# A change to a kernel

A Trainium2 kernel in raw Bass. Each change is traced through the code before it is run; then its result is given, and at the end why.

## The inputs

From the reference program:

~~~python
kernel_name = 'mk_adj_ffn_d2_adj_r2_713ed9'
~~~

The reference program's inputs, by name, type and shape:

~~~text
x: float32 [2048, 128]
adj: int32 [2048, 2048]
L0_gnn_W_gcn: float32 [127, 127]
L0_gnn_W_att: float32 [128, 128]
L0_gnn_a_att: float32 [256, 1]
L0_ffn_weight: float32 [128, 128]
L0_ffn_bias: float32 [128]
L1_gnn_W: float32 [128, 128]
L1_gnn_a: float32 [256, 1]
L1_ffn_Wq_pk: float32 [128, 1024]
L1_ffn_pk_keys: float32 [2, 128, 8, 64]
L1_ffn_Wq: float32 [128, 1024]
L1_ffn_keys_table: float32 [131072, 128]
L1_ffn_values_table: float32 [131072, 128]
L1_ffn_Wo: float32 [1024, 128]
~~~

## The kernel

This version passes the check below. Parts that the changes do not touch are left out, as marked.

~~~python
from contextlib import ExitStack
import concourse.bass as bass
from concourse import mybir
F32 = mybir.dt.float32
BF16 = mybir.dt.bfloat16
I32 = mybir.dt.int32
U32 = mybir.dt.uint32
ALU = mybir.AluOpType
ACT = mybir.ActivationFunctionType
X = mybir.AxisListType.X
P = 128
N = 2048
T = N // P
D = 128
G = 4
GT = T // G
GC = N // G
HEADS = 8
NKEY = 128
TOPK = 16
DK = D // 2
NKV = NKEY * NKEY
QSCALE = float(D) ** -0.5
LN_EPS = 1e-5
MASK_FILL = -9e15
CAUSAL_FILL = -1e30
LOWEST = -3.0e38
ARC_MIN = 1.0 + 1e-7
ARC_ROOT = 4.8828128e-4
NORM2_MIN = 1e-30
MIN_NORM = 1e-15
LNS_EPS = 1e-8
ALPHA = 0.2
RING = 4
QUARTERS = 4
QK = TOPK // QUARTERS
AHEAD = 4
ROWS = 2 * RING
ROW_SLOTS = (3, 6)
OUT_BANKS = ((0, 1, 5, 6), (1, 5, 6))
TURN_BANKS = (2, 3, 4)
GROUPS = [(0, 2), (2, 6), (6, 10), (10, 14), (14, 16)]
GROUP_AT = {21: 0, 47: 1, 62: 2}
QUERY_AT = {22: 0, 33: 1, 48: 2, 57: 3}
SIM_AT = {23: 0, 34: 1, 49: 2, 58: 3}
ELU_AT = {12: 0, 43: 1, 59: 2}
NORM_AT = {17: 0, 44: 1, 60: 2}
ROWS_AT = {21: 0, 47: 1, 62: 2}
BEST_AT = {36: 0, 44: 1, 60: 2}
LATE = {8, 10, 11, 14}
EARLY_ELU_AT = {28: 0, 44: 1, 60: 2}
WIDE_BANKS = (1, 2, 3, 0)
ROW_BANKS = (4, 5, 0, 1)
STAIRS = [(0, 1, 16), (1, 1, 8), (2, 2, 5), (4, 4, 3), (8, 8, 1)]
NCAND = sum(n * w for _, n, w in STAIRS)
class Count:
    def __init__(self):
        self.n = 0
    def one(self):
        self.n += 1
        return 1
def build(nc, x_d, adj_d, wg_d, watt_d, aatt_d, wffn_d, bffn_d, wgat_d, agat_d, wpkq_d, pkk_d, table_d, wo_d, out_d):
    with ExitStack() as ctx:
        def sb(name, shape, dt=F32):
            return ctx.enter_context(nc.sbuf_tensor(name, shape, dt))
        def sem(name):
            return ctx.enter_context(nc.semaphore(name))
        ps = ctx.enter_context(nc.psum_tensor("ps", [P, 8, 512], F32))
# ... lines 69 to 71 left out
        ring = sb("ring", [P, RING, TOPK, 2 * D])
# ... lines 73 to 89 left out
        def prow_of(layer, t):
            s = t % ROW_SLOTS[layer]
            return prow[:, s, :] if s < 3 else stagedf[:, s - 3, :]
# ... lines 93 to 95 left out
        ident = sb("ident", [P, P])
# ... lines 97 to 120 left out
        wpkq = sb("wpkq", [P, 2 * D])
        keyd = sb("keyd", [P, 2 * NKEY])
        wo = sb("wo", [P, D])
# ... lines 124 to 127 left out
        pos = sb("pos", [P, 2, TOPK], U32)
        half = sb("half", [P, 2, 2, TOPK])
        cand = sb("cand", [P, 2, NCAND])
        candr = sb("candr", [P, NCAND])
        best = sb("best", [P, 2, TOPK])
        bpos = sb("bpos", [P, TOPK], U32)
        bposf = sb("bposf", [P, TOPK])
        pick = sb("pick", [P, TOPK, NCAND])
        rowf = sb("rowf", [P, TOPK])
        rows = sb("rows", [P, ROWS, TOPK], U32)
        nbest = sb("nbest", [P, 2])
        wexp = sb("wexp", [P, 2, TOPK])
        wsum = sb("wsum", [P, 2])
        wrec = sb("wrec", [P, 2])
        wgt = sb("wgt", [P, 4, TOPK])
        hoff = sb("hoff", [P, 1])
        fin = sb("fin", [P, 4, D])
        kv_ps, end_ps = ps[:, 1, 2 * D:4 * D], ps[:, 0, 0:2 * D]
        iota_ps = ps[:, 0, 2 * D:2 * D + NCAND]
        cand_ps = ps[:, 0, 2 * D + NCAND:2 * D + 2 * NCAND]
        ident_ps = ps[:, 0, 3 * D:4 * D]
        def diag(t):
            return stagedf[:, 1 + t % 2, :].rearrange("p (k n) -> p k n", k=TOPK)
# ... lines 151 to 165 left out
        rows_ready, tr_full, tr_sb = sem("rows_ready"), sem("tr_full"), sem("tr_sb")
        prep_sb = sem("prep_sb")
        abs_ready, sgn_full, sgn_sb = sem("abs_ready"), sem("sgn_full"), sem("sgn_sb")
        t_ready, wide_full, s2w_ok = sem("t_ready"), sem("wide_full"), sem("s2w_ok")
        p_ready, p_used, pt_full, pt_sb = sem("p_ready"), sem("p_used"), sem("pt_full"), sem("pt_sb")
        hp_full, hp_free, sums_ok = sem("hp_full"), sem("hp_free"), sem("sums_ok")
        h_full, h_sb, s2_full, s2_sb = sem("h_full"), sem("h_sb"), sem("s2_full"), sem("s2_sb")
        bank7_free, act_ln = sem("bank7_free"), sem("act_ln")
        head_in, head_used, wo_in, wo_used = sem("head_in"), sem("head_used"), sem("wo_in"), sem("wo_used")
        qp_full, qp_sb, sim_full, sim_sb, sim_free = sem("qp_full"), sem("qp_sb"), sem("sim_full"), sem("sim_sb"), sem("sim_free")
        best_ready, wexp_ready, rows_full = sem("best_ready"), sem("wexp_ready"), sem("rows_full")
        gathered = [[sem(f"gathered{i}_{q}") for q in range(QUARTERS)] for i in range(RING)]
        slot_free, last_in = sem("slot_free"), sem("last_in")
        diag_ready, sum_full = sem("diag_ready"), sem("sum_full")
        kv_full, kt_full, kt_sb = sem("kv_full"), sem("kt_full"), sem("kt_sb")
        s_full, nmax_full, prob_full = sem("s_full"), sem("nmax_full"), sem("prob_full")
        ot_full, ot_sb, proj_full, bank1_free = sem("ot_full"), sem("ot_sb"), sem("proj_full"), sem("bank1_free")
        out_ready, out_done = sem("out_ready"), sem("out_done")
        block = ctx.enter_context(nc.Block())
        @block.sync
        def _(sp):
            x_t = x_d.rearrange("(t p) d -> p t d", p=P)
            for g in range(G):
                sp.dma_start(xs[:, g * GT:(g + 1) * GT, :], x_t[:, g * GT:(g + 1) * GT, :]).then_inc(in_x[g], 16)
            sp.wait_ge(in_fold, 16 * 4)
            sp.wait_ge(in_w, 16 * 3)
            for t in range(T):
                if t >= 3:
                    sp.wait_ge(staged_free, t - 2)
                sp.dma_start(staged[:, t % 3, :], adj_d[t * P:(t + 1) * P, :]).then_inc(in_adj[t % 3], 16)
            def load_head(h):
                sp.dma_start(wpkq[:, :], wpkq_d[h]).then_inc(head_in, 16)
                sp.dma_start(keyd[0:DK, 0:NKEY], pkk_d[h, 0:DK, :]).then_inc(head_in, 16)
                sp.dma_start(keyd[DK:2 * DK, NKEY:2 * NKEY], pkk_d[h, DK:2 * DK, :]).then_inc(head_in, 16)
            sp.wait_ge(const_ok, 1)
            load_head(0)
            sp.dma_start(wo[:, :], wo_d[0]).then_inc(wo_in, 16)
            with sp.Fori(1, HEADS) as h:
                sp.wait_ge(head_used, 1)
                sp.sem_inc(head_used, -1)
                load_head(h)
                sp.wait_ge(wo_used, 1)
                sp.sem_inc(wo_used, -1)
                sp.dma_start(wo[:, :], wo_d[h]).then_inc(wo_in, 16)
            sp.wait_ge(out_ready, 1)
            o = out_d.rearrange("(t p) d -> p t d", p=P)
            sp.dma_start(o[:, 0:T - 3, :], xs[:, 0:T - 3, :]).then_inc(out_done, 16)
            sp.wait_ge(out_ready, 2)
            sp.dma_start(o[:, T - 3:T, :], xs[:, T - 3:T, :]).then_inc(out_done, 16)
            sp.wait_ge(out_done, 32)
        @block.gpsimd
        def _(pool):
            nc.gpsimd.memset(wg, 0.0).then_inc(wg_zero, 1)
            nc.gpsimd.memset(keyd[:, :], 0.0).then_inc(const_pool, 1)
            nc.gpsimd.memset(ident[:, :], 0.0).then_inc(const_pool, 1)
            nc.gpsimd.memset(causal[:, :], 0.0).then_inc(const_pool, 1)
            nc.gpsimd.memset(hoff[:, :], 0.0).then_inc(const_pool, 1)
            pool.wait_ge(const_pool, 4)
            nc.gpsimd.affine_select(out=ident[:, :], in_=ident[:, :], compare_op=ALU.not_equal, fill=1.0,
                                    base=0, pattern=[[-1, P]], channel_multiplier=1).then_inc(const_pool, 1)
            nc.gpsimd.affine_select(out=causal[:, :], in_=causal[:, :], compare_op=ALU.is_ge, fill=CAUSAL_FILL,
                                    base=0, pattern=[[-1, P]], channel_multiplier=1).then_inc(const_pool, 1)
            nc.gpsimd.iota(iota[:, :], pattern=[[1, NCAND]], base=0, channel_multiplier=0,
                           allow_small_or_imprecise_dtypes=True).then_inc(const_pool, 1)
            pool.wait_ge(const_pool, 7)
            pool.sem_inc(const_ok, 1)
            for g in range(G):
                pool.wait_ge(norm_ok, G + g + 1)
                part = xs[:, g * GT:(g + 1) * GT, :]
                nc.gpsimd.tensor_tensor(part, part, bffn[:, :].unsqueeze(1).to_broadcast([P, GT, D]), ALU.add).then_inc(bias_ok, 1)
            def gather(t):
                pool.wait_ge(rows_full, 1)
                pool.sem_inc(rows_full, -1)
                pool.wait_ge(slot_free, 1)
                pool.sem_inc(slot_free, -1)
                for k in range(TOPK):
                    nc.gpsimd.indirect_dma_start(
                        ring[:, t % RING, k, :], None, table_d,
                        bass.IndirectOffsetOnAxis(ap=rows[:, t % ROWS, k:k + 1], axis=0),
                    ).then_inc(last_in if t == T - 1 and k == TOPK - 1 else gathered[t % RING][k // QK], 16)
            with pool.Fori(0, HEADS):
                for t in range(T):
                    gather(t)
        @block.vector
        def _(dve):
            v = nc.vector
            c = Count()
            S = [sc[:, i, :] for i in range(24)]
            def bc(a, w):
                return a.unsqueeze(2).to_broadcast([P, T, w])
            def ask():
                dve.wait_ge(from_act, 1)
                dve.sem_inc(from_act, -1)
            def moments(lo, hi):
                for t in range(lo, hi):
                    v.bn_stats(stats[:, t, :], xs[:, t, :]).then_inc(dve_done, c.one())
# ... lines 262 to 368 left out
            def masked(layer, t):
                col = slice(t, t + 1)
                if layer == 0:
                    dve.wait_ge(in_adj[t % 3], 16 * (t // 3 + 1))
                    v.tensor_scalar(maskb[:, t, :], staged[:, t % 3, :], 0.0, MASK_FILL, ALU.is_le, ALU.mult).then_inc(dve_done, c.one())
                    dve.wait_ge(dve_done, c.n)
                    dve.sem_inc(staged_free, 1)
                    if t >= ROW_SLOTS[0]:
                        dve.wait_ge(p_used, 1)
                        dve.sem_inc(p_used, -1)
                    v.tensor_tensor_reduce(prow_of(0, t), s2b[:, :], maskb[:, t, :], 1.0, LOWEST,
                                           ALU.add, ALU.max, mrow[:, t:t + 1]).then_inc(dve_done, c.one())
                    dve.wait_ge(dve_done, c.n)
                    v.tensor_tensor(mq[:, col], mrow[:, col], s1[:, col], ALU.add).then_inc(dve_done, c.one())
                    dve.wait_ge(dve_done, c.n)
                    v.tensor_tensor(nb[:, col], s1[:, col], mq[:, col], ALU.subtract).then_inc(t_ready, 1)
                    return
                if t == 0:
                    lifted(0)
                at = c.n
                if t + 1 < T:
                    lifted(t + 1)
                dve.wait_ge(dve_done, at)
                row = prow_of(1, t)
                v.tensor_tensor_reduce(row, row, maskb[:, t, :], 1.0, LOWEST,
                                       ALU.add, ALU.max, mrow[:, col]).then_inc(dve_done, c.one())
                dve.wait_ge(dve_done, c.n)
                v.tensor_scalar(nb[:, col], mrow[:, col], -1.0, None, ALU.mult).then_inc(t_ready, 1)
                if t % RING == RING - 1:
                    dve.sem_inc(slot_free, 1)
# ... lines 399 to 412 left out
            def rows_done(layer):
                dve.wait_ge(p_used, ROW_SLOTS[layer])
                dve.sem_inc(p_used, -ROW_SLOTS[layer])
            def early_elu_in(g):
                cols = slice(g * GC, (g + 1) * GC)
                v.tensor_scalar(hT[:, cols], uf[:, cols], 0.0, None, ALU.min).then_inc(to_act, 1)
# ... lines 419 to 439 left out
            def elu_in(g):
                lo, hi = GROUPS[g]
                part = u[:, lo:hi, :]
                dve.wait_ge(sums_ok, hi)
                v.reciprocal(rinv[:, lo:hi], rsum[:, lo:hi]).then_inc(dve_done, c.one())
                dve.wait_ge(dve_done, c.n)
                v.tensor_tensor(part, part, rinv[:, lo:hi].unsqueeze(2).to_broadcast([P, hi - lo, D]), ALU.mult).then_inc(dve_done, c.one())
                dve.wait_ge(dve_done, c.n)
                v.tensor_scalar(fin[:, 0:hi - lo, :], part, 0.0, None, ALU.min).then_inc(to_act, 1)
            def elu_out(g):
                lo, hi = GROUPS[g]
                part = fin[:, 0:hi - lo, :]
                ask()
                v.scalar_tensor_tensor(part, part, -1.0, u[:, lo:hi, :], ALU.add, ALU.max).then_inc(dve_done, c.one())
                dve.wait_ge(dve_done, c.n)
                v.tensor_tensor(xs[:, lo:hi, :], xs[:, lo:hi, :], part, ALU.add).then_inc(dve_done, c.one())
                dve.wait_ge(dve_done, c.n)
                for t in range(lo, hi):
                    v.bn_stats(stats[:, t, :], xs[:, t, :]).then_inc(dve_done, c.one())
                dve.wait_ge(dve_done, c.n)
                for t in range(lo, hi):
                    v.bn_aggr(mv[:, t, :], stats[:, t, :]).then_inc(dve_done, c.one())
                dve.wait_ge(dve_done, c.n)
                v.tensor_scalar(S[0][:, lo:hi], mv[:, lo:hi, 1], LN_EPS, None, ALU.add).then_inc(to_act, 1)
            def normal(g):
                lo, hi = GROUPS[g]
                var, tmp, r = S[0][:, lo:hi], S[1][:, lo:hi], S[2][:, lo:hi]
                ask()
                v.tensor_tensor(tmp, var, r, ALU.mult).then_inc(dve_done, c.one())
                dve.wait_ge(dve_done, c.n)
                v.tensor_tensor(tmp, tmp, r, ALU.mult).then_inc(dve_done, c.one())
                dve.wait_ge(dve_done, c.n)
                v.tensor_scalar(tmp, tmp, -0.5, 1.5, ALU.mult, ALU.add).then_inc(dve_done, c.one())
                dve.wait_ge(dve_done, c.n)
                v.tensor_tensor(r, r, tmp, ALU.mult).then_inc(dve_done, c.one())
                dve.wait_ge(dve_done, c.n)
                v.scalar_tensor_tensor(S[3][:, lo:hi], mv[:, lo:hi, 0], -1.0, r, ALU.mult, ALU.mult).then_inc(to_act, 1)
# ... lines 477 to 557 left out
            def settle():
                dve.wait_ge(dve_done, c.n)
# ... lines 560 to 572 left out
            def find_second(t):
                for p in range(2):
                    v.max(half[:, p, 0, 8:16], simr[:, p, :])
# ... lines 576 to 596 left out
            def find_best_second(t):
                v.max(best[:, t % 2, 8:16], candr[:, :]).then_inc(best_ready, 1)
            def find_best_index(t):
                v.tensor_copy(bposf[:, 0:8], bpos[:, 0:8])
                v.max_index(bpos[:, 8:16], best[:, t % 2, 8:16], candr[:, :])
            def look_up_1(t):
                v.tensor_copy(bposf[:, 8:16], bpos[:, 8:16])
            def look_up_2(t):
                v.tensor_tensor(pick[:, :, :], bposf[:, :].unsqueeze(2).to_broadcast([P, TOPK, NCAND]),
                                iota_ps.unsqueeze(1).to_broadcast([P, TOPK, NCAND]), ALU.is_equal)
            def look_up_3(t):
                v.tensor_tensor(pick[:, :, :], pick[:, :, :],
                                cand_ps.unsqueeze(1).to_broadcast([P, TOPK, NCAND]), ALU.mult)
            def look_up_4(t):
                v.tensor_reduce(rowf[:, :], pick[:, :, :], X, ALU.add)
            def look_up_5(t):
                v.tensor_copy(rows[:, t % ROWS, :], rowf[:, :]).then_inc(rows_full, 1)
            def weigh_1(t):
                dve.wait_ge(wexp_ready, 1)
                dve.sem_inc(wexp_ready, -1)
                v.reciprocal(wrec[:, t % 2:t % 2 + 1], wsum[:, t % 2:t % 2 + 1])
            def weigh_2(t):
                v.tensor_scalar(wgt[:, t % 4, :], wexp[:, t % 2, :], wrec[:, t % 2:t % 2 + 1], None, ALU.mult)
            def spread(t):
                v.tensor_tensor(diag(t), ident_ps.unsqueeze(1).to_broadcast([P, TOPK, P]),
                                wgt[:, t % 4, :].unsqueeze(2).to_broadcast([P, TOPK, P]), ALU.mult).then_inc(diag_ready, 1)
            def score_max(t):
                dve.wait_ge(s_full, 1)
# ... lines 625 to 637 left out
            def find_halves(t):
                find_start(t)
                if t == 0:
                    v.tensor_copy(iota_ps, iota[:, :])
                    v.tensor_copy(ident_ps, ident[:, :])
                v.drain()
                for f in (find_replace, find_second, find_index):
                    f(t)
                    v.drain()
            def find_all(t):
                for f in (find_rows, find_pairs, find_best, find_best_replace, find_best_second,
                          find_best_index, look_up_1, look_up_2, look_up_3, look_up_4):
                    f(t)
                    v.drain()
                look_up_5(t)
            def step(t, first, last):
                a = (t + AHEAD) % T
                begun = not (first and t == 0)
                find = begun and not (last and t >= T - AHEAD)
                out = not (first and t < 2)
                weigh = begun and not (last and t >= T - AHEAD + 1)
                if t == T - AHEAD and find:
                    v.tensor_scalar(hoff[:, :], hoff[:, :], float(NKV), None, ALU.add)
                if find:
                    find_start(a)
                if out:
                    add_out_1((t - 2) % T)
                v.drain()
                if find:
                    find_replace(a)
                if out:
                    add_out_2((t - 2) % T)
                v.drain()
                if find:
                    find_second(a)
                if begun:
                    score_max((t - 1) % T)
                if not (last and t == T - 1):
                    spread((t + 1) % T)
                v.drain()
                if find:
                    find_index(a)
                if weigh:
                    weigh_1((t + AHEAD - 1) % T)
                v.drain()
                if weigh:
                    weigh_2((t + AHEAD - 1) % T)
                if find:
                    find_all(a)
                if last and t == T - 1:
                    v.drain()
                    dve.sem_inc(out_ready, 1)
            def weigh(t):
                weigh_1(t)
                v.drain()
                weigh_2(t)
            dve.sem_inc(sim_free, 1)
# ... lines 695 to 703 left out
            elu_out(0)
            masked(1, 6)
            normal(0)
            masked(1, 7)
            masked(1, 8)
            find_halves(0)
            find_all(0)
            masked(1, 9)
            masked(1, 10)
            find_halves(1)
            find_all(1)
            weigh(0)
            elu_in(1)
            masked(1, 11)
            elu_out(1)
            masked(1, 12)
            normal(1)
            masked(1, 13)
            masked(1, 14)
            find_halves(2)
            find_all(2)
            weigh(1)
            elu_in(2)
            masked(1, 15)
            elu_out(2)
            find_halves(3)
            normal(2)
            elu_in(3)
            find_all(3)
            dve.wait_ge(p_used, 1)
            dve.sem_inc(p_used, -1)
            spread(0)
            weigh(2)
            find_halves(4)
            elu_out(3)
            find_all(4)
            normal(3)
            elu_in(4)
            elu_out(4)
            normal(4)
            dve.wait_ge(p_used, ROW_SLOTS[1] - 1)
            dve.sem_inc(p_used, -(ROW_SLOTS[1] - 1))
            weigh(AHEAD - 1)
            v.drain()
            for t in range(T):
# ... lines 749 to 770 left out
        def _(act):
            s = nc.scalar
            S = [sc[:, i, :] for i in range(24)]
# ... lines 774 to 781 left out
            act.dma_start(bffn[64:P, :], bffn_d.partition_broadcast(64)).then_inc(in_w, 16)
            def answer(out, in_, func, scale=1.0):
                act.wait_ge(to_act, 1)
                act.sem_inc(to_act, -1)
                s.activation(out, in_, func, scale=scale).then_inc(from_act, 1)
            def turned(reader):
                for g in range(G):
                    act.wait_ge(tr_full, 1)
                    act.sem_inc(tr_full, -1)
                    s.activation(aT[:, g * GC:(g + 1) * GC], ps[:, g, :], ACT.Copy).then_inc(reader, 1)
            def after_ln(out, ln, scale):
                act.wait_ge(act_ln, 1)
                act.sem_inc(act_ln, -1)
                return s.activation(out, ln, ACT.Exp, scale=scale)
# ... lines 796 to 808 left out
            def sinh_parts(x):
# ... lines 810 to 815 left out
                s.activation(S[18], S[17], ACT.Exp)
                s.activation(S[19], S[17], ACT.Exp, scale=-1.0).then_inc(from_act, 1)
            def turned(g):
                act.wait_ge(tr_full, 1)
                act.sem_inc(tr_full, -1)
                s.activation(aT[:, g * GC:(g + 1) * GC], ps[:, g, :], ACT.Copy).then_inc(tr_sb, 1)
            def squares(g, of, out, to):
                for i in range(GT):
                    t = g * GT + i
# ... lines 825 to 827 left out
            act.wait_ge(fold_full, 1)
            s.activation(fold[:, 0, :], ps[:, 4, 0:P], ACT.Copy).then_inc(fold_sb, 1)
            norm_roots()
            act.wait_ge(fold_full, 2)
            s.activation(wga, ps[:, 5, 0:P], ACT.Copy)
            s.activation(work[:, 2 * N + D:2 * N + 3 * D], ps[:, 5, P:3 * P], ACT.Copy).then_inc(fold_sb, 1)
            for g in range(G):
                turned(g)
                if g == 0:
                    act.wait_ge(fold_full, 3)
                    s.activation(w12[:, :, :].rearrange("p l k -> p (l k)"), ps[:, 6, 0:4], ACT.Copy).then_inc(fold_sb, 1)
                act.wait_ge(norm_ok, g + 1)
                squares(g, lambda t: xn[:, t, 1:D], S[3], u)
# ... lines 841 to 861 left out
            def attend(layer):
                def turned_probs(n):
                    act.wait_ge(pt_full, 1)
                    act.sem_inc(pt_full, -1)
                    s.activation(ptg[:, n % 3, :], ps[:, TURN_BANKS[n % 3], :], ACT.Copy).then_inc(pt_sb, 1)
                def probs(t):
                    row = prow_of(layer, t)
# ... lines 869 to 910 left out
            def summed(t):
                act.wait_ge(hp_full, 1)
                act.sem_inc(hp_full, -1)
                s.activation(u[:, t, :], ps[:, OUT_BANKS[1][t % len(OUT_BANKS[1])], 0:D], ACT.Copy).then_inc(sums_ok, 1)
            def rows_in(g):
                lo, hi = GROUPS[g]
# ... lines 917 to 927 left out
            def group_out(g):
                lo, hi = GROUPS[g]
                act.wait_ge(tr_full, 1)
                act.sem_inc(tr_full, -1)
                s.activation(aT[:, lo * P:hi * P], ps[:, 7, 0:(hi - lo) * P], ACT.Copy).then_inc(bank7_free, 1)
            def query_out():
                act.wait_ge(qp_full, 1)
                act.sem_inc(qp_full, -1)
                s.activation(qpk[:, :], ps[:, 7, 0:P], ACT.Copy).then_inc(qp_sb, 1)
            def sim_out(t):
                act.wait_ge(sim_full, 1)
                act.sem_inc(sim_full, -1)
                s.activation(sim[:, t % 2, :], ps[:, 7, 2 * P:4 * P], ACT.Copy).then_inc(sim_sb, 1)
                s.activation(qT[:, t % 8, :], ps[:, 7, P:2 * P], ACT.Copy, scale=QSCALE).then_inc(bank7_free, 1)
            def exp_best(t):
                act.wait_ge(best_ready, 1)
                act.sem_inc(best_ready, -1)
                s.activation(wexp[:, t % 2, :], best[:, t % 2, :], ACT.Exp, bias=nbest[:, t % 2:t % 2 + 1],
                             accum_out=wsum[:, t % 2:t % 2 + 1]).then_inc(wexp_ready, 1)
            def kv_out(t, of=kv_ps):
                act.wait_ge(sum_full, 1)
                act.sem_inc(sum_full, -1)
                act.sem_inc(slot_free, 1)
                s.activation(kv[:, t, :], of, ACT.Copy).then_inc(kv_full, 1)
            attend(0)
            for g in range(G):
# ... lines 954 to 983 left out
            for w in range(G):
                act.wait_ge(wide_full, G + w + 1)
                s.activation(s2w[:, w * GC:(w + 1) * GC], s2b[:, w * GC:(w + 1) * GC], ACT.Copy, scale=ALPHA).then_inc(s2w_ok, 1)
            for g in range(G):
                act.wait_ge(h_full, 1)
                act.sem_inc(h_full, -1)
                s.activation(hBf[:, g * GC:(g + 1) * GC], ps[:, ROW_BANKS[g], :], ACT.Copy).then_inc(h_sb, 1)
            attend(1)
            query_out()
# ... lines 993 to 999 left out
            def project_out(t):
                act.wait_ge(qp_full, 1)
                act.sem_inc(qp_full, -1)
                s.activation(qpk[:, :], ps[:, 2, 0:P], ACT.Copy)
                s.activation(qT[:, t % 8, :], ps[:, 2, P:2 * P], ACT.Copy, scale=QSCALE).then_inc(qp_sb, 1)
                act.wait_ge(sim_full, 1)
                act.sem_inc(sim_full, -1)
                if t == T - 1:
                    act.sem_inc(head_used, 1)
                s.activation(sim[:, t % 2, :], ps[:, 3, 0:2 * P], ACT.Copy).then_inc(sim_sb, 1)
            def softmax(t):
                act.wait_ge(nmax_full, 1)
                act.sem_inc(nmax_full, -1)
                L = (t + 1) * P
                s.activation(prob[:, t % 2, 0:L], ps[:, 4:8, :].rearrange("p b n -> p (b n)")[:, 0:L], ACT.Exp,
                             bias=nmax[:, t % 2:t % 2 + 1], accum_out=psum_row[:, t % 4:t % 4 + 1]).then_inc(prob_full, 1)
            def turned_out(t, parity, key=None):
                for b in range(t // 4 + 1):
                    if key and b == 2:
                        kv_out(key, end_ps)
                        key_out(key)
                    n = min(4, t + 1 - 4 * b)
                    act.wait_ge(pt_full, 1)
                    act.sem_inc(pt_full, -1)
                    s.activation(pts[:, (parity + b) % 2, 0:n * P], ps[:, 2 + (parity + b) % 2, 0:n * P],
                                 ACT.Copy).then_inc(pt_sb, 1)
                act.wait_ge(ot_full, 1)
                act.sem_inc(ot_full, -1)
                s.activation(oT[:, :], ps[:, 1, 0:P], ACT.Copy).then_inc(ot_sb, 1)
            def key_out(t):
                act.wait_ge(kt_full, 1)
                act.sem_inc(kt_full, -1)
                s.activation(kT[:, t * P:(t + 1) * P], ps[:, 2, 0:P], ACT.Copy).then_inc(kt_sb, 1)
            def step(t, first, last):
                if not (last and t >= T - AHEAD + 1):
                    exp_best((t + AHEAD - 1) % T)
                if not (last and t >= T - AHEAD - 1):
                    project_out((t + AHEAD + 1) % T)
                if last and t == T - 1:
                    softmax(t - 1)
                    turned_out(t - 1, PARITY[t - 1], t)
                    return
                if first and t == 0:
                    key_out(0)
                    return
                softmax((t - 1) % T)
                if t > 0:
                    kv_out(t)
                turned_out((t - 1) % T, PARITY[(t - 1) % T])
                if t == 0:
                    kv_out(0)
                key_out(t)
            for t in range(T):
                step(t, True, False)
            with act.Fori(1, HEADS - 1):
                for t in range(T):
                    step(t, False, False)
            for t in range(T):
                step(t, False, True)
            softmax(T - 1)
            turned_out(T - 1, PARITY[T - 1])
        @block.tensor
        def _(pe):
            m = nc.tensor
            def turn(g, passes):
# ... lines 1065 to 1069 left out
            pe.wait_ge(in_wg, 16)
            m.transpose(ps[:, 4, 0:P], wg, ident[:, :]).then_inc(fold_full, 1)
            pe.wait_ge(in_fold, 16 * 4)
            pe.wait_ge(fold_sb, 1)
            m.matmul(ps[:, 5, 0:P], fold[:, 0, :], watt[:, :], start=True, stop=True)
            m.matmul(ps[:, 5, P:2 * P], watt[:, :], fold[:, 0, :], start=True, stop=True)
            m.transpose(ps[:, 5, 2 * P:3 * P], wgat[:, :], ident[:, :]).then_inc(fold_full, 1)
            def tangent(g):
                pe.wait_ge(tr_sb, 1)
# ... lines 1079 to 1106 left out
            def operands_ready():
                pe.wait_ge(h_sb, G)
                pe.sem_inc(h_sb, -G)
                pe.wait_ge(s2_sb, 1)
                pe.sem_inc(s2_sb, -1)
# ... lines 1112 to 1168 left out
            def group(g):
                lo, hi = GROUPS[g]
                pe.wait_ge(rows_ready, 1)
                pe.sem_inc(rows_ready, -1)
                if g > 0:
                    pe.wait_ge(bank7_free, 1)
                    pe.sem_inc(bank7_free, -1)
                for i in range(hi - lo):
                    ins = m.transpose(ps[:, 7, i * P:(i + 1) * P], normed[:, i, :], ident[:, :])
                ins.then_inc(tr_full, 1)
            def query(t):
                if t == 0:
                    pe.wait_ge(head_in, 48)
                    pe.sem_inc(head_in, -48)
                pe.wait_ge(bank7_free, 1)
                pe.sem_inc(bank7_free, -1)
                pe.wait_ge(sim_free, 1)
                pe.sem_inc(sim_free, -1)
                cols = aT[:, t * P:(t + 1) * P]
                m.matmul(ps[:, 7, 0:P], wpkq[:, 0:D], cols, start=True, stop=True)
                m.matmul(ps[:, 7, P:2 * P], wpkq[:, D:2 * D], cols, start=True, stop=True).then_inc(qp_full, 1)
            def similar():
                pe.wait_ge(qp_sb, 1)
                pe.sem_inc(qp_sb, -1)
                m.matmul(ps[:, 7, 2 * P:4 * P], qpk[:, :], keyd[:, :], start=True, stop=True).then_inc(sim_full, 1)
            attend(0)
            for g in range(G):
# ... lines 1196 to 1220 left out
            def rows_out(g):
                if g >= 2:
                    pe.wait_ge(wide_full, G + g - 1)
                for i in range(GT):
                    t = g * GT + i
                    ins = m.matmul(ps[:, ROW_BANKS[g], i * P:(i + 1) * P], aT[:, t * P:(t + 1) * P], wgat[:, :], start=True, stop=True)
                ins.then_inc(h_full, 1)
# ... lines 1228 to 1233 left out
                direct(g)
            own_terms(0)
            own_terms(1)
            for g in range(G):
                rows_out(g)
            operands_ready()
            def landed(h, t, q):
                per = [16 * (QK - (q == QUARTERS - 1 and s == T - 1)) for s in range(t % RING, T, RING)]
                pe.wait_ge(gathered[t % RING][q], h * sum(per) + sum(per[:t // RING + 1]))
            def bank1():
                pe.wait_ge(bank1_free, 1)
                pe.sem_inc(bank1_free, -1)
            def kv_copied():
                pe.wait_ge(kv_full, 1)
                pe.sem_inc(kv_full, -1)
            def sums(h, t, quarters, to=kv_ps):
                for q in quarters:
                    if q == 0:
                        pe.wait_ge(diag_ready, 1)
                        pe.sem_inc(diag_ready, -1)
                    landed(h, t, q)
                    for k in range(q * QK, (q + 1) * QK):
                        if t == T - 1 and k == TOPK - 1:
                            pe.wait_ge(last_in, h * 16 + 16)
                        ins = m.matmul(to, diag(t)[:, k, :], ring[:, t % RING, k, :], start=(k == 0), stop=(k == TOPK - 1))
                    if q == QUARTERS - 1:
                        ins.then_inc(sum_full, 1)
            attend(1)
            query(AHEAD)
            similar()
            bank1()
            sums(0, 0, range(QUARTERS))
            group(3)
            group(4)
            pe.wait_ge(bank7_free, 1)
            pe.sem_inc(bank7_free, -1)
            def project(t):
                if t == 0:
                    pe.wait_ge(head_in, 48)
                    pe.sem_inc(head_in, -48)
                pe.wait_ge(sim_free, 1)
                pe.sem_inc(sim_free, -1)
                cols = aT[:, t * P:(t + 1) * P]
                m.matmul(ps[:, 2, 0:P], wpkq[:, 0:D], cols, start=True, stop=True)
                m.matmul(ps[:, 2, P:2 * P], wpkq[:, D:2 * D], cols, start=True, stop=True).then_inc(qp_full, 1)
                pe.wait_ge(qp_sb, 1)
                pe.sem_inc(qp_sb, -1)
                m.matmul(ps[:, 3, 0:2 * P], qpk[:, :], keyd[:, :], start=True, stop=True).then_inc(sim_full, 1)
            def turn_keys(t):
                m.transpose(ps[:, 2, 0:P], kv[:, t, 0:D], ident[:, :]).then_inc(kt_full, 1)
            def scores(t):
                pe.wait_ge(kt_sb, 1)
                pe.sem_inc(kt_sb, -1)
                past_scores(t)
                own_scores(t)
            def past_scores(t):
                for at in range(0, t * P, 512):
                    w = min(512, t * P - at)
                    ins = m.matmul(ps[:, 4 + at // 512, 0:w], qT[:, t % 8, :], kT[:, at:at + w], start=True, stop=True)
                return ins if t else None
            def own_scores(t):
                own = ps[:, 4 + t // 4, t * P % 512:t * P % 512 + P]
                m.matmul(own, ident[:, :], causal[:, :], start=True, stop=False)
                m.matmul(own, qT[:, t % 8, :], kT[:, t * P:(t + 1) * P], start=False, stop=True).then_inc(s_full, 1)
            def exponentials():
                pe.wait_ge(prob_full, 1)
                pe.sem_inc(prob_full, -1)
            def values(t, parity, bank_free, key=None):
                last = t // 4
                def turn_probs(b):
                    for j in range(4 * b, min(4 * b + 4, t + 1)):
                        ins = m.transpose(ps[:, 2 + (parity + b) % 2, j % 4 * P:(j % 4 + 1) * P],
                                          prob[:, t % 2, j * P:(j + 1) * P], ident[:, :])
                    ins.then_inc(pt_full, 1)
                turn_probs(0)
                bank_free()
                for b in range(last + 1):
                    if b < last and not (key and b == 1):
                        turn_probs(b + 1)
                    pe.wait_ge(pt_sb, 1)
                    pe.sem_inc(pt_sb, -1)
                    for j in range(4 * b, min(4 * b + 4, t + 1)):
                        ins = m.matmul(ps[:, 1, 0:P], kv[:, j, D:2 * D], pts[:, (parity + b) % 2, j % 4 * P:(j % 4 + 1) * P],
                                       start=(j == 0), stop=(j == t))
                    if key and b == 1:
                        sums(HEADS - 1, key, (QUARTERS - 1,), end_ps)
                        kv_copied()
                        turn_keys(key)
                        pe.wait_ge(kt_sb, 1)
                        pe.sem_inc(kt_sb, -1)
                        own_scores(key)
                        turn_probs(b + 1)
                ins.then_inc(ot_full, 1)
                if t == 0:
                    pe.wait_ge(wo_in, 16)
                    pe.sem_inc(wo_in, -16)
                pe.wait_ge(ot_sb, 1)
                pe.sem_inc(ot_sb, -1)
                m.matmul(ps[:, 1, P:2 * P], oT[:, :], wo[:, :], start=True, stop=True).then_inc(proj_full, 1)
            def step(h, t, first, last):
                if not (last and t >= T - AHEAD - 1):
                    project((t + AHEAD + 1) % T)
                if first and t == 0:
                    kv_copied()
                    turn_keys(0)
                    scores(0)
                    return
                if last and t == T - 1:
                    sums(h, t, (0,), end_ps)
                    exponentials()
                    past_scores(t).then_inc(s_full, 1)
                    sums(h, t, (1, 2), end_ps)
                    values(t - 1, PARITY[t - 1], bank1, t)
                    return
                if t == 0:
                    exponentials()
                    values(T - 1, PARITY[T - 1], bank1)
                    bank1()
                    sums(h, 0, range(QUARTERS))
                    kv_copied()
                else:
                    if t > 1:
                        bank1()
                    sums(h, t, range(QUARTERS))
                    exponentials()
                    values(t - 1, PARITY[t - 1], kv_copied)
                turn_keys(t)
                scores(t)
            for t in range(T):
                step(0, t, True, False)
            with pe.Fori(1, HEADS - 1) as h:
                for t in range(T):
                    step(h, t, False, False)
# ... lines 1367 to 1370 left out
PARITY = [sum(s // 4 + 1 for s in range(t)) % 2 for t in range(T)]
def kernel(x, adj, L0_gnn_W_gcn, L0_gnn_W_att, L0_gnn_a_att, L0_ffn_weight, L0_ffn_bias, L1_gnn_W, L1_gnn_a,
# ... lines 1373 to 1395 left out
    args = [nc.dram_tensor(n, a.shape, mybir.dt.from_np(a.dtype), kind="ExternalInput").ap() for n, a in arrays.items()]
    args.append(nc.dram_tensor("out", (N, D), F32, kind="ExternalOutput").ap())
# ... lines 1398 to 1401 left out
~~~

## The check

Each version is built for the chip and then run in the instruction-level simulator with its race detector on. The run must end, and the outputs must be finite and agree with the reference within bounds. A version can fail by a data race, a semaphore race, a deadlock, NaN or inf, wrong values, a read of memory that it has not written, or a refusal by the build. The simulator fills memory that was never written with NaN and refuses most reads of bytes that still belong to an earlier tile.

## Change 1, to the kernel above

~~~diff
--- before.py
+++ after.py
@@ -5,6 +5,7 @@
 BF16 = mybir.dt.bfloat16
 I32 = mybir.dt.int32
 U32 = mybir.dt.uint32
+U8 = mybir.dt.uint8
 ALU = mybir.AluOpType
 ACT = mybir.ActivationFunctionType
 X = mybir.AxisListType.X
@@ -36,6 +37,10 @@
 QK = TOPK // QUARTERS
 AHEAD = 4
 ROWS = 2 * RING
+ROW_BYTES = 2 * D * 4
+LOADED = 32
+def by_rows(t, first):
+    return t % RING == RING - 1 and not (first and t == RING - 1)
 ROW_SLOTS = (3, 6)
 OUT_BANKS = ((0, 1, 5, 6), (1, 5, 6))
 TURN_BANKS = (2, 3, 4)
@@ -134,6 +139,8 @@
         bposf = sb("bposf", [P, TOPK])
         pick = sb("pick", [P, TOPK, NCAND])
         rowf = sb("rowf", [P, TOPK])
+        rowl = sb("rowl", [P, TOPK])
+        offs = sb("offs", [1, P], I32)
         rows = sb("rows", [P, ROWS, TOPK], U32)
         nbest = sb("nbest", [P, 2])
         wexp = sb("wexp", [P, 2, TOPK])
@@ -171,11 +178,12 @@
         hp_full, hp_free, sums_ok = sem("hp_full"), sem("hp_free"), sem("sums_ok")
         h_full, h_sb, s2_full, s2_sb = sem("h_full"), sem("h_sb"), sem("s2_full"), sem("s2_sb")
         bank7_free, act_ln = sem("bank7_free"), sem("act_ln")
-        head_in, head_used, wo_in, wo_used = sem("head_in"), sem("head_used"), sem("wo_in"), sem("wo_used")
+        head_in, wo_in, wo_used = sem("head_in"), sem("wo_in"), sem("wo_used")
         qp_full, qp_sb, sim_full, sim_sb, sim_free = sem("qp_full"), sem("qp_sb"), sem("sim_full"), sem("sim_sb"), sem("sim_free")
         best_ready, wexp_ready, rows_full = sem("best_ready"), sem("wexp_ready"), sem("rows_full")
         gathered = [[sem(f"gathered{i}_{q}") for q in range(QUARTERS)] for i in range(RING)]
-        slot_free, last_in = sem("slot_free"), sem("last_in")
+        slot_free = sem("slot_free")
+        rowl_full, offs_full, offs_sb, rows_in_sem = sem("rowl_full"), sem("offs_full"), sem("offs_sb"), sem("rows_in_sem")
         diag_ready, sum_full = sem("diag_ready"), sem("sum_full")
         kv_full, kt_full, kt_sb = sem("kv_full"), sem("kt_full"), sem("kt_sb")
         s_full, nmax_full, prob_full = sem("s_full"), sem("nmax_full"), sem("prob_full")
@@ -200,13 +208,24 @@
             sp.wait_ge(const_ok, 1)
             load_head(0)
             sp.dma_start(wo[:, :], wo_d[0]).then_inc(wo_in, 16)
-            with sp.Fori(1, HEADS) as h:
-                sp.wait_ge(head_used, 1)
-                sp.sem_inc(head_used, -1)
-                load_head(h)
-                sp.wait_ge(wo_used, 1)
-                sp.sem_inc(wo_used, -1)
-                sp.dma_start(wo[:, :], wo_d[h]).then_inc(wo_in, 16)
+            table_bytes = table_d.rearrange("r d -> (r d)").bitcast(U8).rearrange("(o n) -> o n", o=1)
+            def fetch_rows():
+                sp.wait_ge(offs_sb, 1)
+                sp.sem_inc(offs_sb, -1)
+                for c in range(0, P, LOADED):
+                    _, at = nc.values_load_multi_w_load_instructions(
+                        offs[0:1, c:c + LOADED], engines=(mybir.EngineType.SP,), min_val=0, max_val=(HEADS * NKV - 1) * ROW_BYTES,
+                        skip_runtime_bounds_check_because="row numbers are sums of a head's offset and two positions")
+                    for i in range(LOADED):
+                        sp.dma_start(ring[c + i:c + i + 1, RING - 1, TOPK - 1, :].bitcast(U8),
+                                     table_bytes[:, bass.ds(at[i], ROW_BYTES)]).then_inc(rows_in_sem, 16)
+            for t in range(T):
+                if by_rows(t, True):
+                    fetch_rows()
+            with sp.Fori(1, HEADS):
+                for t in range(T):
+                    if by_rows(t, False):
+                        fetch_rows()
             sp.wait_ge(out_ready, 1)
             o = out_d.rearrange("(t p) d -> p t d", p=P)
             sp.dma_start(o[:, 0:T - 3, :], xs[:, 0:T - 3, :]).then_inc(out_done, 16)
@@ -233,19 +252,21 @@
                 pool.wait_ge(norm_ok, G + g + 1)
                 part = xs[:, g * GT:(g + 1) * GT, :]
                 nc.gpsimd.tensor_tensor(part, part, bffn[:, :].unsqueeze(1).to_broadcast([P, GT, D]), ALU.add).then_inc(bias_ok, 1)
-            def gather(t):
+            def gather(t, first):
                 pool.wait_ge(rows_full, 1)
                 pool.sem_inc(rows_full, -1)
                 pool.wait_ge(slot_free, 1)
                 pool.sem_inc(slot_free, -1)
-                for k in range(TOPK):
+                for k in range(TOPK - by_rows(t, first)):
                     nc.gpsimd.indirect_dma_start(
                         ring[:, t % RING, k, :], None, table_d,
                         bass.IndirectOffsetOnAxis(ap=rows[:, t % ROWS, k:k + 1], axis=0),
-                    ).then_inc(last_in if t == T - 1 and k == TOPK - 1 else gathered[t % RING][k // QK], 16)
-            with pool.Fori(0, HEADS):
+                    ).then_inc(gathered[t % RING][k // QK], 16)
+            for t in range(T):
+                gather(t, True)
+            with pool.Fori(1, HEADS):
                 for t in range(T):
-                    gather(t)
+                    gather(t, False)
         @block.vector
         def _(dve):
             v = nc.vector
@@ -607,10 +628,14 @@
             def look_up_3(t):
                 v.tensor_tensor(pick[:, :, :], pick[:, :, :],
                                 cand_ps.unsqueeze(1).to_broadcast([P, TOPK, NCAND]), ALU.mult)
-            def look_up_4(t):
-                v.tensor_reduce(rowf[:, :], pick[:, :, :], X, ALU.add)
-            def look_up_5(t):
-                v.tensor_copy(rows[:, t % ROWS, :], rowf[:, :]).then_inc(rows_full, 1)
+            def row_numbers(t, first):
+                return rowl if by_rows(t, first) else rowf
+            def look_up_4(t, first):
+                v.tensor_reduce(row_numbers(t, first)[:, :], pick[:, :, :], X, ALU.add)
+            def look_up_5(t, first):
+                if by_rows(t, first):
+                    dve.sem_inc(rowl_full, 1)
+                v.tensor_copy(rows[:, t % ROWS, :], row_numbers(t, first)[:, :]).then_inc(rows_full, 1)
             def weigh_1(t):
                 dve.wait_ge(wexp_ready, 1)
                 dve.sem_inc(wexp_ready, -1)
@@ -644,12 +669,14 @@
                 for f in (find_replace, find_second, find_index):
                     f(t)
                     v.drain()
-            def find_all(t):
+            def find_all(t, first):
                 for f in (find_rows, find_pairs, find_best, find_best_replace, find_best_second,
-                          find_best_index, look_up_1, look_up_2, look_up_3, look_up_4):
+                          find_best_index, look_up_1, look_up_2, look_up_3):
                     f(t)
                     v.drain()
-                look_up_5(t)
+                look_up_4(t, first)
+                v.drain()
+                look_up_5(t, first)
             def step(t, first, last):
                 a = (t + AHEAD) % T
                 begun = not (first and t == 0)
@@ -683,7 +710,7 @@
                 if weigh:
                     weigh_2((t + AHEAD - 1) % T)
                 if find:
-                    find_all(a)
+                    find_all(a, first and t < T - AHEAD)
                 if last and t == T - 1:
                     v.drain()
                     dve.sem_inc(out_ready, 1)
@@ -707,11 +734,11 @@
             masked(1, 7)
             masked(1, 8)
             find_halves(0)
-            find_all(0)
+            find_all(0, True)
             masked(1, 9)
             masked(1, 10)
             find_halves(1)
-            find_all(1)
+            find_all(1, True)
             weigh(0)
             elu_in(1)
             masked(1, 11)
@@ -721,7 +748,7 @@
             masked(1, 13)
             masked(1, 14)
             find_halves(2)
-            find_all(2)
+            find_all(2, True)
             weigh(1)
             elu_in(2)
             masked(1, 15)
@@ -729,14 +756,14 @@
             find_halves(3)
             normal(2)
             elu_in(3)
-            find_all(3)
+            find_all(3, True)
             dve.wait_ge(p_used, 1)
             dve.sem_inc(p_used, -1)
             spread(0)
             weigh(2)
             find_halves(4)
             elu_out(3)
-            find_all(4)
+            find_all(4, True)
             normal(3)
             elu_in(4)
             elu_out(4)
@@ -1004,8 +1031,6 @@
                 s.activation(qT[:, t % 8, :], ps[:, 2, P:2 * P], ACT.Copy, scale=QSCALE).then_inc(qp_sb, 1)
                 act.wait_ge(sim_full, 1)
                 act.sem_inc(sim_full, -1)
-                if t == T - 1:
-                    act.sem_inc(head_used, 1)
                 s.activation(sim[:, t % 2, :], ps[:, 3, 0:2 * P], ACT.Copy).then_inc(sim_sb, 1)
             def softmax(t):
                 act.wait_ge(nmax_full, 1)
@@ -1030,11 +1055,23 @@
                 act.wait_ge(kt_full, 1)
                 act.sem_inc(kt_full, -1)
                 s.activation(kT[:, t * P:(t + 1) * P], ps[:, 2, 0:P], ACT.Copy).then_inc(kt_sb, 1)
-            def step(t, first, last):
+            def offsets_out():
+                act.wait_ge(offs_full, 1)
+                act.sem_inc(offs_full, -1)
+                s.activation(offs[:, :], ps[0:1, 2, 0:P], ACT.Copy, scale=float(ROW_BYTES)).then_inc(offs_sb, 1)
+            def load_head(h):
+                act.dma_start(wpkq[:, :], wpkq_d[h]).then_inc(head_in, 16)
+                act.dma_start(keyd[0:DK, 0:NKEY], pkk_d[h, 0:DK, :]).then_inc(head_in, 16)
+                act.dma_start(keyd[DK:2 * DK, NKEY:2 * NKEY], pkk_d[h, DK:2 * DK, :]).then_inc(head_in, 16)
+            def step(h, t, first, last):
                 if not (last and t >= T - AHEAD + 1):
                     exp_best((t + AHEAD - 1) % T)
                 if not (last and t >= T - AHEAD - 1):
                     project_out((t + AHEAD + 1) % T)
+                if t + AHEAD + 1 == T - 1 and not last:
+                    load_head(h + 1)
+                if t % RING == 0 and not (first and t == 0):
+                    offsets_out()
                 if last and t == T - 1:
                     softmax(t - 1)
                     turned_out(t - 1, PARITY[t - 1], t)
@@ -1046,16 +1083,20 @@
                 if t > 0:
                     kv_out(t)
                 turned_out((t - 1) % T, PARITY[(t - 1) % T])
+                if t == 1 and not first:
+                    act.wait_ge(wo_used, 1)
+                    act.sem_inc(wo_used, -1)
+                    act.dma_start(wo[:, :], wo_d[h]).then_inc(wo_in, 16)
                 if t == 0:
                     kv_out(0)
                 key_out(t)
             for t in range(T):
-                step(t, True, False)
-            with act.Fori(1, HEADS - 1):
+                step(0, t, True, False)
+            with act.Fori(1, HEADS - 1) as h:
                 for t in range(T):
-                    step(t, False, False)
+                    step(h, t, False, False)
             for t in range(T):
-                step(t, False, True)
+                step(HEADS - 1, t, False, True)
             softmax(T - 1)
             turned_out(T - 1, PARITY[T - 1])
         @block.tensor
@@ -1237,24 +1278,29 @@
             for g in range(G):
                 rows_out(g)
             operands_ready()
-            def landed(h, t, q):
-                per = [16 * (QK - (q == QUARTERS - 1 and s == T - 1)) for s in range(t % RING, T, RING)]
-                pe.wait_ge(gathered[t % RING][q], h * sum(per) + sum(per[:t // RING + 1]))
+            def landed(h, t, q, first):
+                def per(first):
+                    return [16 * (QK - (q == QUARTERS - 1 and by_rows(s, first))) for s in range(t % RING, T, RING)]
+                if first:
+                    pe.wait_ge(gathered[t % RING][q], sum(per(True)[:t // RING + 1]))
+                else:
+                    pe.wait_ge(gathered[t % RING][q], (h - 1) * sum(per(False)) + sum(per(True)) + sum(per(False)[:t // RING + 1]))
             def bank1():
                 pe.wait_ge(bank1_free, 1)
                 pe.sem_inc(bank1_free, -1)
             def kv_copied():
                 pe.wait_ge(kv_full, 1)
                 pe.sem_inc(kv_full, -1)
-            def sums(h, t, quarters, to=kv_ps):
+            def sums(h, t, quarters, first, to=kv_ps):
                 for q in quarters:
                     if q == 0:
                         pe.wait_ge(diag_ready, 1)
                         pe.sem_inc(diag_ready, -1)
-                    landed(h, t, q)
+                    landed(h, t, q, first)
                     for k in range(q * QK, (q + 1) * QK):
-                        if t == T - 1 and k == TOPK - 1:
-                            pe.wait_ge(last_in, h * 16 + 16)
+                        if by_rows(t, first) and k == TOPK - 1:
+                            pe.wait_ge(rows_in_sem, 16 * P)
+                            pe.sem_inc(rows_in_sem, -16 * P)
                         ins = m.matmul(to, diag(t)[:, k, :], ring[:, t % RING, k, :], start=(k == 0), stop=(k == TOPK - 1))
                     if q == QUARTERS - 1:
                         ins.then_inc(sum_full, 1)
@@ -1262,7 +1308,7 @@
             query(AHEAD)
             similar()
             bank1()
-            sums(0, 0, range(QUARTERS))
+            sums(0, 0, range(QUARTERS), True)
             group(3)
             group(4)
             pe.wait_ge(bank7_free, 1)
@@ -1316,7 +1362,7 @@
                         ins = m.matmul(ps[:, 1, 0:P], kv[:, j, D:2 * D], pts[:, (parity + b) % 2, j % 4 * P:(j % 4 + 1) * P],
                                        start=(j == 0), stop=(j == t))
                     if key and b == 1:
-                        sums(HEADS - 1, key, (QUARTERS - 1,), end_ps)
+                        sums(HEADS - 1, key, (QUARTERS - 1,), False, end_ps)
                         kv_copied()
                         turn_keys(key)
                         pe.wait_ge(kt_sb, 1)
@@ -1330,7 +1376,13 @@
                 pe.wait_ge(ot_sb, 1)
                 pe.sem_inc(ot_sb, -1)
                 m.matmul(ps[:, 1, P:2 * P], oT[:, :], wo[:, :], start=True, stop=True).then_inc(proj_full, 1)
+            def turn_offsets():
+                pe.wait_ge(rowl_full, 1)
+                pe.sem_inc(rowl_full, -1)
+                m.transpose(ps[0:1, 2, 0:P], rowl[:, TOPK - 1:TOPK], ident[:, :]).then_inc(offs_full, 1)
             def step(h, t, first, last):
+                if t % RING == 0 and not (first and t == 0):
+                    turn_offsets()
                 if not (last and t >= T - AHEAD - 1):
                     project((t + AHEAD + 1) % T)
                 if first and t == 0:
@@ -1339,22 +1391,22 @@
                     scores(0)
                     return
                 if last and t == T - 1:
-                    sums(h, t, (0,), end_ps)
+                    sums(h, t, (0,), False, end_ps)
                     exponentials()
                     past_scores(t).then_inc(s_full, 1)
-                    sums(h, t, (1, 2), end_ps)
+                    sums(h, t, (1, 2), False, end_ps)
                     values(t - 1, PARITY[t - 1], bank1, t)
                     return
                 if t == 0:
                     exponentials()
                     values(T - 1, PARITY[T - 1], bank1)
                     bank1()
-                    sums(h, 0, range(QUARTERS))
+                    sums(h, 0, range(QUARTERS), False)
                     kv_copied()
                 else:
                     if t > 1:
                         bank1()
-                    sums(h, t, range(QUARTERS))
+                    sums(h, t, range(QUARTERS), first)
                     exponentials()
                     values(t - 1, PARITY[t - 1], kv_copied)
                 turn_keys(t)
~~~

### Trace

1. The diff, hunk by hunk.
 - Constants: `U8`, `ROW_BYTES` = 1024, `LOADED` = 32, and `by_rows(t, first)`, true for t = 3, 7, 11, 15 except t = 3 in the first head.
 - SBUF: `rowl` [128,16] fp32 and `offs` [1,128] int32.
 - Semaphores: `head_used` and `last_in` go; `rowl_full`, `offs_full`, `offs_sb` and `rows_in_sem` come.
 - SP: the head loop is replaced by `fetch_rows`, 128 one-row DMAs into `ring[.., 3, 15, :]` at register byte offsets.
 - Pool: the first head is unrolled, with 15 gathers for `by_rows` tiles.
 - DVE: `look_up_4` and `look_up_5` choose `rowl` or `rowf`.
 - ACT: `load_head`, the `wo` load and `offsets_out` (reads `ps[0:1, 2, 0:P]`, writes `offs`).
 - PE: `landed` counts per head kind, `sums` waits on `rows_in_sem`, and `turn_offsets` writes `ps[0:1, 2, 0:P]`.

2. Trip counts. DVE step t finds tile t+4. In head 0, steps 3, 7, 11 give tiles 7, 11, 15. Step 15 calls `find_all(3, first and t < T - AHEAD)`, which is `find_all(3, False)`, so tile 3 of head 1 uses `rowl`. PE and ACT run the offset pair at t = 4, 8, 12 in head 0 and t = 0, 4, 8, 12 afterwards. SP runs 3 fetches, then 4 per head. All are 3 + 7*4 = 31, so no count starves.

3. `landed` for slot 3, quarter 3: head 0 gives 64, 112, 160, 208, and a later head adds 192. The Pool issues 4 gathers in that quarter for tile 3 of head 0 and 3 for each later `by_rows` tile, that is 64 then 48 each. For h = 1, t = 3 the wait is 0 + 208 + 48 = 256, which matches.

4. Is `rowl` complete before PE reads it? `look_up_4` is followed by `v.drain()`, then `dve.sem_inc(rowl_full, 1)`; the Trainium skill (PSUM) accepts an increment after a drain as completion. Could DVE rewrite it too soon? The tile 11 write is in DVE step 7, after `score_max(6)` waits on `s_full` from PE step 6, and the transpose was in PE step 4. PE matmuls complete in program order, so this closes.

5. Is slot 3, k = 15 free when SP writes it? Tile 7's fetch follows `offs_sb`, which follows the PE step 4 transpose, issued after the step 3 sums. MATMULs complete in order. The fetched rows add 128*16 = 2048 to `rows_in_sem`, and PE waits for all 2048 before using k = 15. The next batch needs the step 8 transpose, after that wait and subtraction. No partial batch can meet it.

6. `offs` reuse: ACT writes it again in step 8. PE step 7 waited on all 128 DMAs, hence on the SP loads in front of them, and ACT step 8 waits on `offs_full` after that. Ordered.

7. Head weights: ACT loads head h+1 at t = 10, after `project_out(15)` has waited on `sim_full`, so PE has finished with `wpkq` and `keyd`. PE takes `head_in` 48 at step 11, in `project(0)`. For `wo`, ACT issues at t = 1 after `turned_out(0)`; PE waits on `wo_in` only after `ot_full`, so neither waits in a circle in the printed lines. The `wo_used` increment is not printed and is left alone.

8. Legality: the transpose takes `rowl[:, 15:16]`, [128,1], and puts [1,128] fp32 in PSUM. ACT reads PSUM and writes int32 SBUF. The largest byte offset is below 8*16384*1024 = 2^27, a row number times 1024, so exact in fp32. The SBUF growth is small. The register load of 32 values per call is a builder matter that the Trainium skill does not say.

9. Now PSUM bank 2 at step 4 of head 0. PE order:
 `m.transpose(ps[0:1, 2, 0:P], rowl[:, TOPK - 1:TOPK], ident[:, :]).then_inc(offs_full, 1)`
 then `project(9)`:
 `m.matmul(ps[:, 2, 0:P], wpkq[:, 0:D], cols, start=True, stop=True)`.
 Is there a wait between them for ACT's copy? `project` waits only on `sim_free` (and `head_in` for t = 0). `offs_sb` is consumed by SP alone. The matmul covers partition 0, columns 0 to 127, exactly the transposed offsets, and `start=True` overwrites them.

10. Does ACT perhaps read first? ACT order in step 4 is `exp_best(7)`, `project_out(9)`, then `offsets_out()`. `project_out` waits on `qp_full` and `sim_full`, which come after both projection matmuls. So `offsets_out` always reads after the overwrite. This is fully ordered, not a race: the value is simply the wrong one. The next bank 2 write is `turn_probs(0)` behind `exponentials()`, whose `prob_full` comes from `softmax(3)` issued after `offsets_out`, with the sums in between going to bank 1. No race there either.

11. What reaches SP? `ps[0, 2, 0:128]` holds feature 0 of the query projection for the 128 tokens of tile 9. ACT multiplies by 1024 and stores int32. Projections of normalised activations take both signs, so among 128 some offsets are almost surely negative. SP loads them with the runtime bounds check skipped and uses `table_bytes[:, bass.ds(at[i], ROW_BYTES)]`. A negative byte offset, or its unsigned reading near 2^32, lies outside the table of 2^27 bytes. Positive ones land on unrelated rows at arbitrary byte positions.

12. Does any instance escape? Only the last head at t = 12, where `t >= T - AHEAD - 1` skips both project and `project_out`. The first instance, head 0 step 4, does not.

13. Weighing: synchronisation and counts close. The certain fault is the overwrite of the transposed row numbers before ACT copies them, on every schedule. It is met at tile 7's fetch, where negative offsets should make the DMA leave the table. If the simulator tolerates those addresses, wrong bytes enter the sums and the result is wrong values or NaN. The forecast is an out-of-bounds access first, with wrong values as the main alternative.

Verdict before the run: it reads memory that it has not written, or goes out of bounds (chance of passing: 3 in 100).

### Result

The version read memory that it had not written, or went out of bounds.

~~~text
OOBError: RegAP byte_offset=4294943482 out of bounds for memref table with byte size max_offset=134217728
~~~

## Trying a fix

Steps 9 to 11 found it: `project` overwrites the transposed row numbers before `offsets_out` reads bank 2. The byte_offset 4294943482 is 2^32 minus 23814, a negative scaled projection, against the table's max_offset 134217728. The transpose must follow `project`, whose `qp_sb` wait frees the bank.

~~~diff
--- before.py
+++ after.py
@@ -1382,8 +1382,8 @@
                 m.transpose(ps[0:1, 2, 0:P], rowl[:, TOPK - 1:TOPK], ident[:, :]).then_inc(offs_full, 1)
             def step(h, t, first, last):
+                if not (last and t >= T - AHEAD - 1):
+                    project((t + AHEAD + 1) % T)
                 if t % RING == 0 and not (first and t == 0):
                     turn_offsets()
-                if not (last and t >= T - AHEAD - 1):
-                    project((t + AHEAD + 1) % T)
                 if first and t == 0:
                     kv_copied()
~~~

PE now takes the order ACT already has, `project_out` then `offsets_out`. The next bank 2 write follows `exponentials()`, whose `softmax` comes after the offset copy. Counts stay equal, and `rowl_full` comes from the previous DVE step, so no new circle appears. The unprinted `wo_used` increment and the never reached row DMAs, with their 2048 count, could still hide a second fault. Chance of passing: 77 in 100.

The patched version passed the check.

The pass confirms the overwrite and the counts behind it; the patched version was not run on a chip. It cures the fault. At t = 12 of the last head `project` is skipped, so there earlier `kt_sb` and `pt_sb` waits free the bank. "never reached row DMAs" is false: the stopped address was one that a row DMA used. The `wo_used` increment stayed unread.

## Why change 1 failed

The deciding rule is that a `start=True` matmul replaces the data in the columns and partitions that it writes, whoever still has to read them. It is in the Trainium skill (PSUM); the order of reader and writer comes from the code.

Before the change each result that a head step puts in bank 2 had its copy awaited before the next write: `qp_sb` after the projections, `kt_sb` after the keys and `pt_sb` after the probabilities. The transposed offsets came without such a wait.

A chip would be harmed too: the code hands the DMA wrong or outside addresses, and the skill's hang page lists an invalid address as a cause of aborts. Not run there.

The trace in hindsight. Steps 9 to 11 decided it: the overwrite, ACT's later read and the negative offsets match the message.

Step 10 is wrong in "The next bank 2 write is `turn_probs(0)`". At step 4 `PARITY[3]` is (1 + 1 + 1) % 2 = 1, so `turn_probs(0)` writes bank 3. The next bank 2 write is `turn_keys(4)`, still behind `exponentials()`, so the conclusion holds. Its "always reads after the overwrite" has the one exception that step 12 gives. Step 4 overstates the skill's PSUM page, which asks for the increment on the drain instruction itself, not on a separate one after it; this did not decide the run.

The counts recomputed (31 fetches; 208, 192 and 256; 2048) stand. Step 8 left the register load of 32 values open; the run got past the build, and the patched version passed with it. Step 13's choice between an out-of-bounds stop and wrong values is settled by the message. The runs showed no second fault.

To carry over. When a change borrows a PSUM region for a new result, list the next writer of that region, on whichever engine, and the place of the new copy in its own engine's order, and find the wait that holds the writer back until the copy is done.
